# A change to a kernel

A Trainium2 kernel in raw Bass. Each change is traced through the code before it is run; then its result is given, and at the end why.

## The inputs

The reference program's inputs, by name, type and shape:

~~~text
x: float32 [32, 112, 512]
ctx_2048: float32 [32, 375, 512]
mask_BxS2_ik0: int32 [32, 375]
L0_attn_qkv: float32 [512, 1536]
L0_attn_o_proj: float32 [512, 512]
L0_attn_gamma: float32 [512]
L0_attn_beta: float32 [512]
L0_xattn_Wq: float32 [512, 512]
L0_xattn_bq: float32 [512]
L0_xattn_Wk: float32 [512, 512]
L0_xattn_bk: float32 [512]
L0_xattn_Wv: float32 [512, 512]
L0_xattn_bv: float32 [512]
L0_xattn_Wo: float32 [512, 512]
L0_xattn_bo: float32 [512]
L0_xattn_ln_gamma: float32 [512]
L0_xattn_ln_beta: float32 [512]
L0_xattn_residual_scale: float32 []
L0_ffn_w1: float32 [2048, 512]
L0_ffn_b1: float32 [2048]
L0_ffn_w2: float32 [512, 2048]
L0_ffn_b2: float32 [512]
~~~

## The kernel

This version passes the check below. Parts that the changes do not touch are left out, as marked.

~~~python
from contextlib import ExitStack
import concourse.bass as bass
from concourse import mybir
F32 = mybir.dt.float32
F32R = mybir.dt.float32r
BF16 = mybir.dt.bfloat16
I32 = mybir.dt.int32
ALU = mybir.AluOpType
ACT = mybir.ActivationFunctionType
AX_X = mybir.AxisListType.X
AX_XY = mybir.AxisListType.XY
B, S, D = 32, 112, 512
T = 375
TP = 376
P = 128
C = D // P
GB = 4
NG = B // GB
GT = GB * S
# ... lines 20 to 23 left out
HID = 2048
M = HID // P
EPS = 1e-5
QMAX = 127.0
QEPS = 1e-8
ROUND = 12582912.0
E50 = 5.184705528587072e21
EM50 = 1.9287498479639178e-22
XSCALE = float(HD) ** -0.5
ASCALE = float(D) ** -0.5
RES = 4
UT = 2
PASSES = ((0, 0), (0, 1), (1, 0))
LEFT = {}
def wait(eng, sem, value):
    if isinstance(value, int) and value <= 0:
        return
    eng.wait_ge(sem, value)
# ... lines 42 to 51 left out
class Names:
    def __init__(self, nc, ctx, tag):
        self.nc, self.ctx, self.tag = nc, ctx, tag
    def sb(self, name, shape, dt=F32):
        return self.ctx.enter_context(self.nc.sbuf_tensor(f"{self.tag}_{name}", shape, dt))
    def banks(self, name, n, dt=F32, width=512):
        return [self.ctx.enter_context(self.nc.psum_tensor(f"{self.tag}_{name}{i}", [P, width], dt)) for i in range(n)]
    def sem(self, name):
        if self.tag == "sa":
            LEFT.setdefault("counts", []).append(self.nc.alloc_semaphore(name=f"{self.tag}_{name}"))
            return LEFT["counts"][-1]
        return self.ctx.enter_context(self.nc.semaphore(f"{self.tag}_{name}"))
def row(ap, n=S):
    return ap.rearrange("(a d) -> a d", a=1).broadcast_to([n, ap.shape[0]])
def self_attention(nc, x, wqT, wkT, wvT, wo, gamma, beta, xwq, xbq, w1, w2, xw, ctxT, tokens, wraw, wA, wZ, wQ, w1q, w2q, sw1, sw2, x1_d, q_d):
# ... lines 67 to 71 left out
    LEFT.update(w1q=w1q, w2q=w2q, stays=stays, cx=[t[:, :, 0:TP] for t in xn], wo=(qraw, xw[2]), x1_out=x1_out, q_out=q_out, qb=qb)
    with ExitStack() as ctx:
# ... lines 74 to 94 left out
        st, mv, ve, rstd = (n.sb("st", [S, GB, 6]), n.sb("mv", [S, GB, 2]), n.sb("ve", [S, GB]), n.sb("rstd", [S, GB]))
# ... lines 96 to 104 left out
        stat, ve_ok, rstd_ok, xhat_ok = n.sem("stat"), n.sem("ve_ok"), n.sem("rstd_ok"), n.sem("xhat_ok")
# ... lines 106 to 122 left out
        LAST = NG - 1
# ... lines 124 to 129 left out
        def pieces(g):
            lo = g * GT % D
# ... lines 132 to 140 left out
        def _(sp):
# ... lines 142 to 153 left out
            def rows(g):
                sp.dma_start(own[g % 2][:, 0:tiles(g), :], x_t[:, tile0(g):tile0(g) + tiles(g), :]).then_inc(r_in[g % 2], 16)
# ... lines 156 to 255 left out
        def _(act):
# ... lines 257 to 260 left out
            def queries(g, chunks=range(C)):
                for c in chunks:
# ... lines 263 to 265 left out
                    bank = query_bank(g, c)
# ... lines 267 to 279 left out
            def turned(g):
                for c in range(C):
# ... lines 282 to 285 left out
                    nc.scalar.activation(xnT[:, c, :], bX[c][:, 0:GT], ACT.Identity,
                                         bias=bet[:, c:c + 1], scale=gam[:, c:c + 1]).then_inc(xnT_ok, 1)
            def mixed(g):
                for c in range(C):
                    act.wait_ge(ut_done, 4 * g + c + 1)
                    nc.scalar.activation(gT[:, c, :], bX[c][:, 0:GT], ACT.Identity,
                                         bias=bet[:, c:c + 1], scale=gam[:, c:c + 1]).then_inc(u32_ok, 1)
                    for at, size, to in pieces(g):
                        high = nc.scalar.activation(u[0][:, c, to:to + size], bX[c][:, at:at + size], ACT.Identity,
                                                    bias=bet[:, c:c + 1], scale=gam[:, c:c + 1])
# ... lines 296 to 339 left out
        def _(dve):
# ... lines 341 to 345 left out
            def statistics(g):
                if g == 0:
                    dve.wait_ge(x0_in, 16)
                else:
                    dve.wait_ge(x_in[g % 2], 16 * ((g + 1) // 2))
                for j in range(GB):
                    nc.vector.bn_stats(st[:, j, :], xh[g % 2][:, j, :]).then_inc(stat, 1)
                dve.wait_ge(stat, 8 * g + 4)
                dve.sem_inc(agg_go)
                for j in range(GB):
                    nc.vector.bn_aggr(mv[:, j, :], st[:, j, :]).then_inc(stat, 1)
                dve.wait_ge(stat, 8 * g + 8)
                nc.vector.tensor_scalar(ve[:], mv[:, :, 1], EPS, None, ALU.add).then_inc(ve_ok, 1)
# ... lines 359 to 399 left out
            def unit(g):
                par, pair = g % 2, g // 2
                nch = C if par == 0 else 1
                scale = sw1[:, pair * C:pair * C + C] if par == 0 else sw2[:, pair:pair + 1]
                tile = unit_rows(g)
                line = tile[:].rearrange("p c d -> p (c d)")
                rows = tile[:] if par == 0 else line
# ... lines 407 to 430 left out
            def split(g):
                wait(dve, g_done, 4 * g)
                for c in range(C):
# ... lines 434 to 436 left out
                    nc.vector.tensor_tensor(xn[1][:, c, :], xnT[:, c, :], xn[0][:, c, :].bitcast(F32),
                                            ALU.subtract).then_inc(xlo_ok, 1)
            def body(g):
# ... lines 440 to 449 left out
                if g == LAST:
                    dve.wait_ge(g_done, 4 * NG)
# ... lines 452 to 456 left out
                nc.vector.tensor_tensor(sc[:].rearrange("p b s -> p (b s)"), bS[0:S, 0:GT],
                                        causal[:].rearrange("p b s -> p (b s)"), ALU.add).then_inc(sc_ok, 1)
# ... lines 459 to 461 left out
                nc.vector.tensor_scalar(nbias[:], nmax[:], -ASCALE, None, ALU.mult).then_inc(nb_ok, 1)
# ... lines 463 to 467 left out
                for j in range(GB):
                    nc.vector.tensor_scalar(pr[:, j, :], pr[:, j, :], rinv[:, j:j + 1], None, ALU.mult).then_inc(pn_ok, 1)
# ... lines 470 to 515 left out
        def _(pe):
# ... lines 517 to 595 left out
            def body(g):
# ... lines 597 to 613 left out
                for part in (range(C - 1), range(C - 1, C)):
                    pe.wait_ge(g_ok, 4 * g + part[-1] + 1)
# ... lines 616 to 642 left out
            idle = xnT[:, 0, 0:D // 2].bitcast(BF16)
# ... lines 644 to 665 left out
def cross_attention(nc, ctxT, maskT, craw, w, bk, bv, bo, ln_gamma, ln_beta, rscale, x1_d, q_d, x2_d, x2_first, amax):
    later = ExitStack()
    x2_out = [later.enter_context(nc.semaphore(f"left_x2_out{p}")) for p in range(2)]
    LEFT.update(later=later, x2_out=x2_out)
    with ExitStack() as ctx:
        n = Names(nc, ctx, "xa")
        NT = B * S // P
# ... lines 673 to 678 left out
        identb, w1q, w2q = n.sb("identb", [P, P], BF16), LEFT["w1q"], LEFT["w2q"]
# ... lines 680 to 688 left out
        CR = 2
# ... lines 690 to 692 left out
        st, mv, ve, rstd, rr = n.sb("st", [P, 6]), n.sb("mv", [P, 2]), n.sb("ve", [P, 1]), n.sb("rstd", [P, 1]), n.sb("rr", [P, 1])
        ve2, rstd2, ve3, rstd3 = (n.sb(k, [P, 1]) for k in ("ve2", "rstd2", "ve3", "rstd3"))
        rows, top = n.sb("rows", [P, NT]), n.sb("top", [P, 1])
# ... lines 696 to 704 left out
        o_done, dl_ok, st_ok, mv_ok, ve_ok, rstd_ok, rr_ok = n.sem("o_done"), n.sem("dl_ok"), n.sem("st_ok"), n.sem("mv_ok"), n.sem("ve_ok"), n.sem("rstd_ok"), n.sem("rr_ok")
        x1b_ok, y_ok, y2_ok, st2_ok, mv2_ok, ve2_ok, rstd2_ok = n.sem("x1b_ok"), n.sem("y_ok"), n.sem("y2_ok"), n.sem("st2_ok"), n.sem("mv2_ok"), n.sem("ve2_ok"), n.sem("rstd2_ok")
# ... lines 707 to 722 left out
        def pieces(b):
            lo = b * S % (CR * P)
# ... lines 725 to 741 left out
        def _(sp):
# ... lines 743 to 755 left out
            sp.wait_ge(x1_out, 16 * NG)
            sp.dma_start(wraw_o[:], xwo).then_inc(wo_in, 16)
            sp.wait_ge(q_out, 16 * (NG + 1))
# ... lines 759 to 776 left out
        def _(pool):
            nc.gpsimd.memset(half[:], -0.5).then_inc(const_ok, 1)
            nc.gpsimd.memset(ones[:], 1.0).then_inc(const_ok, 1)
            pool.wait_ge(q_out, 16 * (NG + 1))
# ... lines 781 to 786 left out
            def x1_beta(t):
# ... lines 788 to 790 left out
                nc.gpsimd.tensor_tensor(x1[t % 2][:], x1[t % 2][:], bet[:], ALU.add).then_inc(x1b_ok, 1)
            def norm(t):
                pool.wait_ge(ve_ok, t + 1)
                nc.gpsimd.tensor_tensor(rstd[:], ve[:], half[:], ALU.pow).then_inc(rstd_ok, 1)
# ... lines 795 to 797 left out
            def body(b, par, pair):
                tail = tile_of(b - 1)
                for h in range(C):
                    if not (last(b) and h >= 2):
                        pool.wait_ge(pr_ok, 12 * b + 3 * h + 3)
                        wait(pool, ps_ok, 4 * b + h)
                        nc.gpsimd.tensor_tensor(psum01[:], third(h, 0), third(h, 1), ALU.add).then_inc(p01_ok, 1)
# ... lines 805 to 807 left out
                        nc.gpsimd.tensor_tensor(psum[:, :, value_columns(h)], psum01[:], third(h, 2), ALU.add).then_inc(ps_ok, 1)
# ... lines 809 to 820 left out
        def _(act):
# ... lines 822 to 827 left out
            def keys(b, m):
                act.wait_ge(k_done, 4 * b + m + 1)
                nc.scalar.activation(kf[:, m, :], bKV[0][:, 0:TP], ACT.Identity, bias=bkt[:, m:m + 1]).then_inc(k_ok, 1)
# ... lines 831 to 835 left out
            def attended_high(h):
                lo = (B - 1) * S % (CR * P)
                act.wait_ge(at_ok, 2 * (B - 1) + 1)
                act.wait_ge(o_done, NT - CR)
                nc.scalar.activation(cT[0][:, h, lo:lo + S], at[:, value_columns(h)], ACT.Identity, bias=bvt[:, h:h + 1]).then_inc(cthi_ok, 1)
# ... lines 841 to 845 left out
            def probabilities(b, block):
                act.wait_ge(sc_done, 3 * b + block + 1)
                for h, t, size, slot in score_pieces[block]:
# ... lines 849 to 851 left out
                    nc.scalar.activation(pr[h][:, :, t * S:(t + size) * S], bSC[0:TW, :, slot * S:(slot + size) * S], ACT.Exp,
                                         scale=XSCALE).then_inc(exp_ok, 1)
# ... lines 854 to 873 left out
            for i, ints, bank in w2_blocks:
                act.wait_ge(w2_turn, i + 1)
                nc.scalar.copy(ints, bank.rearrange("p (m o) -> p m o", m=M2)).then_inc(w2_ok, 1)
        @block.vector
        def _(dve):
            def split_low(b, par):
                dve.wait_ge(chi_ok, b)
                nc.vector.tensor_tensor(cx[par][1], craw, cx[par][0].bitcast(F32), ALU.subtract).then_inc(clo_ok, 1)
# ... lines 882 to 884 left out
            nc.vector.tensor_scalar(keep[:], keep[:], 0.5, E50, ALU.is_gt, ALU.mult).then_inc(top_ok, 1)
# ... lines 886 to 889 left out
            nc.vector.tensor_tensor(rs2[:], rs[:], rs[:], ALU.mult).then_inc(top_ok, 1)
            dve.wait_ge(top_ok, 5)
            def output_weights(c):
# ... lines 893 to 895 left out
                nc.vector.tensor_tensor(w["o"][1][:, c, :], wraw_o[:, c, :], w["o"][0][:, c, :].bitcast(F32), ALU.subtract).then_inc(wo_ok, 1)
            def high_part(b, h, at=at):
                for lo, size, to in pieces(b):
                    hi = nc.vector.tensor_scalar(cT[0][:, h, to:to + size], at[:, h % 2 * S + lo:h % 2 * S + lo + size], bvt[:, h:h + 1], None, ALU.add)
                hi.then_inc(cthi_ok, 1)
            def low_part(b, h, at=at):
                dve.wait_ge(cthi_ok, 4 * b + h + 1)
                for lo, size, to in pieces(b):
                    low = nc.vector.scalar_tensor_tensor(out=cT[1][:, h, to:to + size], in0=at[:, h % 2 * S + lo:h % 2 * S + lo + size],
                                                         scalar=bvt[:, h:h + 1], in1=cT[0][:, h, to:to + size].bitcast(F32),
                                                         op0=ALU.add, op1=ALU.subtract)
                low.then_inc(ctlo_ok, 1)
            def attended(b, p):
                q, bank = 2 * b + p, bPV[p]
                if first(b) and p == 0:
                    dve.wait_ge(q_out, 16 * (NG + 1))
                dve.wait_ge(sum_done, q + 1)
                nc.vector.reciprocal(rinv, bank[:, 2 * S:4 * S]).then_inc(ri_ok, 1)
                dve.wait_ge(ri_ok, q + 1)
                nc.vector.tensor_tensor(at, bank[:, 0:2 * S], rinv, ALU.mult).then_inc(at_ok, 1)
# ... lines 916 to 922 left out
            def attended_last():
# ... lines 924 to 927 left out
                def rest(h):
                    own = rinv[:, value_columns(h)]
                    dve.wait_ge(ri_ok, q + h)
                    nc.vector.tensor_tensor(own, pair_bank(B - 1, h)[:, value_columns(h)], own, ALU.mult).then_inc(at_ok, 1)
# ... lines 932 to 937 left out
                nc.vector.tensor_tensor(at, bPV[0][:, 0:2 * S], rinv, ALU.mult).then_inc(at_ok, 1)
# ... lines 939 to 945 left out
            def biased_norm1(t, st, mv):
                o = bKV[1][:, 0:D]
                dve.wait_ge(o_done, t + 1)
                nc.vector.bn_stats(st[:], o).then_inc(st_ok, 1)
                dve.wait_ge(st_ok, t + 1)
                dve.sem_inc(agg_go)
                nc.vector.bn_aggr(mv[:], st[:]).then_inc(mv_ok, 1)
                dve.wait_ge(mv_ok, t + 1)
                nc.vector.tensor_scalar(ve[:], mv[:, 1:2], rs2[:, 0:1], EPS, ALU.mult, ALU.add).then_inc(ve_ok, 1)
                dve.wait_ge(y2_ok, t)
                nc.vector.scalar_tensor_tensor(out=dl, in0=o, scalar=mv[:, 0:1], in1=gam[:], op0=ALU.subtract,
                                               op1=ALU.mult).then_inc(y_ok, 1)
            def result_sum(t):
                dve.wait_ge(rstd_ok, t + 1)
                nc.vector.tensor_tensor(rr[:], rstd[:], rs[:], ALU.mult).then_inc(rr_ok, 1)
                dve.wait_ge(rr_ok, t + 1)
                dve.wait_ge(y_ok, t + 1)
                dve.wait_ge(x1b_ok, t + 1)
                nc.vector.scalar_tensor_tensor(out=x1[t % 2][:], in0=dl, scalar=rr[:, 0:1], in1=x1[t % 2][:], op0=ALU.mult,
                                               op1=ALU.add).then_inc(y2_ok, 1)
            def result_moments(t, mv, ve2):
                dve.wait_ge(y2_ok, t + 1)
                nc.vector.bn_stats(st[:], x1[t % 2][:]).then_inc(st2_ok, 1)
                dve.wait_ge(st2_ok, t + 1)
                dve.sem_inc(agg_go)
                nc.vector.bn_aggr(mv[:], st[:]).then_inc(mv2_ok, 1)
                dve.wait_ge(mv2_ok, t + 1)
                nc.vector.tensor_scalar(ve2[:], mv[:, 1:2], EPS, None, ALU.add).then_inc(ve2_ok, 1)
            def result_norm(t, mv, rstd2):
                dve.wait_ge(rstd2_ok, t + 1)
                nc.vector.tensor_scalar(x1[t % 2][:], x1[t % 2][:], mv[:, 0:1], rstd2[:, 0:1], ALU.subtract, ALU.mult).then_inc(x2_ok, 1)
            def result_max(t):
                dve.wait_ge(x2_ok, t + 1)
                nc.vector.tensor_reduce(rows[:, t:t + 1], x1[t % 2][:], AX_X, ALU.max,
                                        apply_absolute_value=True).then_inc(amax_ok, 1)
            def tail1(t, mv=mv, st=st):
                if t == 0:
                    dve.wait_ge(small_in, 16 * NSMALL)
                    dve.wait_ge(q_out, 16 * (NG + 1))
                dve.wait_ge(o_done, t + 1)
                nc.vector.tensor_tensor(dl, bKV[1][:, 0:D], bot[:], ALU.add).then_inc(dl_ok, 1)
                dve.wait_ge(dl_ok, t + 1)
                nc.vector.bn_stats(st[:], dl).then_inc(st_ok, 1)
                dve.wait_ge(st_ok, t + 1)
                dve.sem_inc(agg_go)
                nc.vector.bn_aggr(mv[:], st[:]).then_inc(mv_ok, 1)
                dve.wait_ge(mv_ok, t + 1)
                nc.vector.tensor_scalar(ve[:], mv[:, 1:2], rs2[:, 0:1], EPS, ALU.mult, ALU.add).then_inc(ve_ok, 1)
                nc.vector.scalar_tensor_tensor(out=dl, in0=dl, scalar=mv[:, 0:1], in1=gam[:], op0=ALU.subtract,
                                               op1=ALU.mult).then_inc(y_ok, 1)
            def tail2(t):
                dve.wait_ge(rstd_ok, t + 1)
                nc.vector.tensor_tensor(rr[:], rstd[:], rs[:], ALU.mult).then_inc(rr_ok, 1)
                dve.wait_ge(rr_ok, t + 1)
                dve.wait_ge(y_ok, t + 1)
                dve.wait_ge(x1b_ok, t + 1)
                nc.vector.scalar_tensor_tensor(out=x1[t % 2][:], in0=dl, scalar=rr[:, 0:1], in1=x1[t % 2][:], op0=ALU.mult,
                                               op1=ALU.add).then_inc(y2_ok, 1)
                dve.wait_ge(y2_ok, t + 1)
                nc.vector.bn_stats(st[:], x1[t % 2][:]).then_inc(st2_ok, 1)
                dve.wait_ge(st2_ok, t + 1)
                dve.sem_inc(agg_go)
                nc.vector.bn_aggr(mv[:], st[:]).then_inc(mv2_ok, 1)
                dve.wait_ge(mv2_ok, t + 1)
                nc.vector.tensor_scalar(ve2[:], mv[:, 1:2], EPS, None, ALU.add).then_inc(ve2_ok, 1)
            def tail3(t):
                dve.wait_ge(rstd2_ok, t + 1)
                nc.vector.tensor_scalar(x1[t % 2][:], x1[t % 2][:], mv[:, 0:1], rstd2[:, 0:1], ALU.subtract, ALU.mult).then_inc(x2_ok, 1)
                dve.wait_ge(x2_ok, t + 1)
                nc.vector.tensor_reduce(rows[:, t:t + 1], x1[t % 2][:], AX_X, ALU.max,
# ... lines 1016 to 1019 left out
            def limits(b, block):
                for i, (h, t0, size, slot) in enumerate(score_pieces[block]):
# ... lines 1022 to 1024 left out
            def body(b, par, pair):
# ... lines 1026 to 1035 left out
                if last(b):
                    biased_norm1(tail, st, mv)
# ... lines 1038 to 1055 left out
            result_moments(NT - 1, mv, ve3)
# ... lines 1057 to 1059 left out
            nc.vector.tensor_reduce(top[:], rows[:, 0:NT - 1], AX_X, ALU.max).then_inc(top_ok, 1)
            dve.wait_ge(top_ok, 6)
            row_maxima(0, top)
            result_norm(NT - 1, mv, rstd3)
            result_max(NT - 1)
            dve.wait_ge(amax_ok, NT)
            row_maxima(2, rows[:, NT - 1:NT])
        @block.tensor
        def _(pe):
            def keys(b, par, m):
                wait(pe, k_ok, 4 * b + m)
                for c in range(C):
                    for k, (l, r) in enumerate(PASSES):
# ... lines 1073 to 1075 left out
            def values(b, par, t):
# ... lines 1077 to 1080 left out
                for c in range(C):
                    for k, (l, r) in enumerate(PASSES):
# ... lines 1083 to 1085 left out
            def output(b):
                t = tile_of(b)
                own = slice(t % CR * P, t % CR * P + P)
# ... lines 1089 to 1092 left out
                biased = t >= NT - 2
                if last(b):
                    pe.wait_ge(y_ok, t)
# ... lines 1096 to 1098 left out
                if biased:
                    pe.wait_ge(one_ok, 1)
                    nc.tensor.matmul(bKV[1][:, 0:D], one, bot[0:1, :], start=True, stop=False)
                for c in range(C):
                    if last(b):
                        pe.wait_ge(ctlo_ok, 4 * b + c + 1)
                    for k, (l, r) in enumerate(PASSES):
                        mm = nc.tensor.matmul(bKV[1][:, 0:D], cT[l][:, c, own], w["o"][r][:, c, :],
                                              start=c == 0 and k == 0 and not biased, stop=c == C - 1 and k == 2)
# ... lines 1108 to 1113 left out
            def attend(b, par, h):
                s, bank = 4 * b + h, pair_bank(b, h)
# ... lines 1116 to 1122 left out
                for t in range(TC):
                    for j in range(NJ):
                        mm = nc.tensor.matmul(bank[j * HD:(j + 1) * HD, value_columns(h)], v[par][:, t, h * P + j * HD:h * P + (j + 1) * HD],
# ... lines 1126 to 1138 left out
            def scores(b, par, block):
# ... lines 1140 to 1143 left out
                for i in range(TC + 1):
                    h, t = divmod((TC + 1) * block + i, TC)
                    for j in range(NJ):
                        own = slice(j * HD, (j + 1) * HD)
# ... lines 1148 to 1182 left out
            for i, ints, bank in w2_blocks:
                wait(pe, w2_ok, i - NJ + 1)
                for m in range(M2):
                    mm = nc.tensor.transpose(bank[:, m * P:(m + 1) * P], ints[:, m, :], identb[:])
# ... lines 1187 to 1190 left out
def ffn(nc, w1q, w2q, sw1, sw2, b1, b2, x2_d, x2_first, amax, h_d, out):
    with ExitStack() as ctx:
        n = Names(nc, ctx, "ff")
        HALF = RES * GT
        hr = n.sb("hr", [P, M, HALF])
        Q4, M2 = M // 4, M // 2
        hs = n.sb("hs", [P, 2, Q4 * GT])
        TU = UT * P
        NU = B * S // TU
# ... lines 1200 to 1210 stand in the diff
        hq = n.sb("hq", [P, 2, M, TU], BF16)
        W = Q4 * GT
        hqf = hq[:].rearrange("p u m t -> p (u m t)")
        ring = [hqf[:, 0:2 * W].bitcast(F32), hqf[:, 2 * W:4 * W].bitcast(F32), hs[:, 0, :], hs[:, 1, :]]
        b1t, b2t, s2 = n.sb("b1", [P, M]), n.sb("b2", [P, D]), n.sb("s2", [P, D])
        diag = s2[:].rearrange("p (c q) -> p c q", c=C)
        s1x = n.sb("s1x", [P, M])
        xm = n.sb("xm", [P, 4])
        spread = n.sb("spread", [P, P])
        hm, hx = n.sb("hm", [P, NG * 4 + 2]), n.sb("hx", [P, 4])
        warm = n.sb("warm", [P, 1])
# ... lines 1222 to 1228 stand in the diff
        small_in, b2_in, x_in = n.sem("small_in"), n.sem("b2_in"), [n.sem(f"x_in{p}") for p in range(2)]
        zero_ok, const_ok = n.sem("zero_ok"), n.sem("const_ok")
        xm_ok, xsp_ok, xt_all, xs_ok = n.sem("xm_ok"), n.sem("xsp_ok"), n.sem("xt_all"), n.sem("xs_ok")
        diag_ok, row_done, row_ok = n.sem("diag_ok"), n.sem("row_done"), n.sem("row_ok")
        xra_ok, xr_ok, xq_ok, xt_done, xqT_ok = n.sem("xra_ok"), n.sem("xr_ok"), n.sem("xq_ok"), n.sem("xt_done"), n.sem("xqT_ok")
# ... lines 1234 to 1243 stand in the diff
        block = ctx.enter_context(nc.Block())
        x_v = x2_d.rearrange("(g b) s d -> g s b d", b=GB)
        xr_v = x2_d.rearrange("b s d -> (b s) d").rearrange("(u j p) d -> u p j d", j=UT, p=P)
        out_v = out.rearrange("b s d -> (b s) d").rearrange("(u j p) d -> u p j d", j=UT, p=P)
        h_v = h_d.rearrange("g k p w -> (g k p w)").rearrange("(p m t) -> p m t", p=P, m=M)
        def last(g):
            return isinstance(g, int) and g == NG - 1
        def round_tokens(eng, on, g, par):
            wait(eng, x_in[par], 8 * (g - par) + (16 if par else 0))
            for j in range(GB):
                on.tensor_scalar(xt[par][:, j, :], xt[par][:, j, :], xm[0:S, 3:4], ROUND, ALU.mult, ALU.add).then_inc(xr_ok, 1)
            wait(eng, xt_done, 4 * g)
            for j in range(GB):
                eng.wait_ge(xr_ok, 4 * g + j)
                on.tensor_scalar(xq[:, j, :], xt[par][:, j, :], -ROUND, None, ALU.add).then_inc(xq_ok, 1)
        def hidden_part(u, lo, hi):
# ... lines 1260 to 1267 stand in the diff
            if stop - start > 4:
                with eng.Fori(start // 2 + 1, stop // 2) as g:
                    body(g * 2, 0)
                    body(g * 2 + 1, 1)
            else:
                for g in range(start + 2, stop):
                    body(g, g % 2)
        @block.sync
        def _(sp):
            def load_x(g, par):
                wait(sp, xq_ok, 4 * (g - 1))
                if g == 2:
                    sp.wait_ge(xqa_ok, len(OTHER))
                if g == NG - 1:
# ... lines 1282 to 1284 left out
            def spill(g, par):
                for k in range(4):
                    sp.wait_ge(h_ok, M * g + Q4 * (k + 1))
                    sp.dma_start(h_v[:, Q4 * k:Q4 * (k + 1), (g - RES) * GT:(g - RES + 1) * GT],
                                 ring[k].rearrange("p (m t) -> p m t", m=Q4)).then_inc(h_out[k], 16)
                    if k == 0 and g + 2 < NG:
                        load_x(g + 2, par)
            load_x(1, 1)
            sp.dma_start(b1t[:], b1).then_inc(small_in, 16)
# ... lines 1294 to 1303 stand in the diff
            def hidden_back(i):
                u, k = divmod(i, 4)
                if k == 0:
                    narrowed(sp, u)
                own = (slice(None), slice(Q4 * k, Q4 * (k + 1)), slice(u * TU, (u + 1) * TU))
# ... lines 1309 to 1316 stand in the diff
                    hidden_back(sent)
# ... lines 1318 to 1328 stand in the diff
                nc.gpsimd.memset(t[:], 0.0).then_inc(zero_ok, 1)
                pool.wait_ge(zero_ok, i + 1)
                nc.gpsimd.affine_select(out=t[:], in_=t[:], compare_op=ALU.not_equal, fill=1.0, base=0,
                                        pattern=[[-1, P]], channel_multiplier=1).then_inc(const_ok, 1)
                if i == 0:
                    nc.gpsimd.memset(magic[:], ROUND).then_inc(const_ok, 1)
                    nc.gpsimd.memset(minus[:], -ROUND).then_inc(const_ok, 1)
            nc.gpsimd.memset(ones[:], 1.0).then_inc(const_ok, 1)
            nc.gpsimd.memset(half[:], -0.5).then_inc(const_ok, 1)
            pool.wait_ge(const_ok, 6)
            pool.wait_ge(xs_ok, 3)
            pool.wait_ge(xq_ok, 4)
# ... lines 1341 to 1349 stand in the diff
                nc.gpsimd.tensor_scalar(nmean[:], mv[:, :, 0], -1.0, None, ALU.mult).then_inc(pow_ok, 1)
                nc.gpsimd.tensor_tensor(rstd[:, u % 3, :], ve[:], half[:, 0:UT], ALU.pow).then_inc(pow_ok, 1)
                pool.wait_ge(pow_ok, 2 * u + 2)
                nc.gpsimd.tensor_tensor(shift[:, u % 3, :], nmean[:], rstd[:, u % 3, :], ALU.mult).then_inc(rstd_ok, 1)
            def norm_last(u, j):
                pool.wait_ge(ve_ok, u + j + 1)
                if j == 0:
# ... lines 1357 to 1366 stand in the diff
                        norm_last(u, j)
        @block.scalar
        def _(act):
            act.wait_ge(const_ok, 3)
            nc.scalar.activation(warm[:], magic[:], ACT.Gelu)
            act.wait_ge(xs_ok, 2)
            for i, (j, cols) in enumerate(OTHER):
                nc.scalar.activation(xt[0][:, j, cols], xt[0][:, j, cols], ACT.Identity, bias=magic[0:S, 0:1], scale=xm[0:S, 3:4]).then_inc(xra_ok, 1)
                act.wait_ge(xra_ok, i + 1)
                nc.scalar.activation(xq[:, j, cols], xt[0][:, j, cols], ACT.Identity, bias=minus[0:S, 0:1]).then_inc(xqa_ok, 1)
# ... lines 1377 to 1383 left out
            def hidden(g, par, where):
                for k in range(4):
                    for m in range(Q4):
                        i = k * Q4 + m
                        act.wait_ge(h_done, M * g + i + 1)
                        if m == 0 and where is None:
                            wait(act, h_out[k], 16 * (g - RES))
                            wait(act, hm_ok, 4 * (g - 1) + k + 1 if g > RES else 0)
                        dst = hr[:, i, span(g * GT, GT)] if where else ring[k][:, m * GT:(m + 1) * GT]
                        nc.scalar.activation(dst, bF[i % 4][:, 0:GT], ACT.Gelu, bias=b1t[:, i:i + 1],
                                             scale=s1x[:, i:i + 1]).then_inc(h_ok, 1)
            groups(act, lambda g, par: hidden(g, par, True), 0, RES)
            groups(act, lambda g, par: hidden(g, par, None), RES, NG)
            def normalised(u):
                act.wait_ge(rstd_ok, u + 1)
                for j in range(UT):
                    nc.scalar.activation(acc[u % 3][:, j, :], acc[u % 3][:, j, :], ACT.Identity, bias=shift[:, u % 3, j:j + 1],
                                         scale=rstd[:, u % 3, j:j + 1]).then_inc(o_ok, 1)
# ... lines 1402 to 1410 stand in the diff
                if u >= NUH:
                    act.wait_ge(h_in[u - NUH], 16 * 4)
# ... lines 1413 to 1421 stand in the diff
            normalised(NU - 2)
        @block.vector
        def _(dve):
            nc.vector.tensor_reduce(xm[0:S, 0:1], amax[:], AX_X, ALU.max).then_inc(xm_ok, 1)
            dve.wait_ge(xm_ok, 1)
            nc.vector.tensor_copy(spread[0:S, :], xm[0:S, 0:1].broadcast_to([S, P])).then_inc(xsp_ok, 1)
            dve.wait_ge(xt_all, 1)
            nc.vector.tensor_reduce(xm[:, 1:2], bF[0][:, 0:S], AX_X, ALU.max).then_inc(xm_ok, 1)
            dve.wait_ge(xm_ok, 2)
            nc.vector.tensor_scalar(xm[:, 2:3], xm[:, 1:2], 1.0 / QMAX, QEPS, ALU.mult, ALU.max).then_inc(xs_ok, 1)
# ... lines 1432 to 1434 left out
            def absmax(g, par, where):
                for k in range(4):
                    if where:
                        dve.wait_ge(h_ok, M * g + Q4 * (k + 1))
                        nc.vector.tensor_reduce(hm[:, span(4 * g + k, 1)], hr[:, Q4 * k:Q4 * (k + 1), span(g * GT, GT)],
                                                AX_XY, ALU.max, apply_absolute_value=True).then_inc(hm_ok, 1)
                    src = ring[k]
                    ends = () if where else (2, 3, 4) if last(g) and k == 3 else (Q4,)
                    for i, (lo, hi) in enumerate(zip((0,) + ends, ends)):
                        dve.wait_ge(h_ok, M * g + Q4 * k + hi)
                        nc.vector.tensor_reduce(hm[:, span(4 * g + k + i, 1)], src[:, lo * GT:hi * GT], AX_X,
                                                ALU.max, apply_absolute_value=True).then_inc(hm_ok, 1)
                    if k == 1 and not last(g):
                        tokens(g + 1, 1 - par)
            def tokens(g, par):
                wait(dve, h_done, M * (g - 1))
# ... lines 1451 to 1453 left out
            for j, cols in FIRST:
                nc.vector.tensor_scalar(xt[0][:, j, cols], xt[0][:, j, cols], xm[0:S, 3:4], ROUND, ALU.mult, ALU.add).then_inc(xr_ok, 1)
            for i, (j, cols) in enumerate(FIRST):
                dve.wait_ge(xr_ok, i + 1)
                nc.vector.tensor_scalar(xq[:, j, cols], xt[0][:, j, cols], -ROUND, None, ALU.add).then_inc(xq_ok, 2 if i == 2 else 1)
            nc.vector.tensor_scalar(s1x[:], sw1[:], xm[:, 2:3], None, ALU.mult).then_inc(xs_ok, 1)
# ... lines 1460 to 1463 left out
            for c in range(C):
                nc.vector.tensor_scalar(diag[:, c, :], identf[:], sw2[:, c:c + 1], None, ALU.mult).then_inc(diag_ok, 1)
            groups(dve, lambda g, par: absmax(g, par, True), 0, RES)
            groups(dve, lambda g, par: absmax(g, par, None), RES, NG)
            dve.wait_ge(hm_ok, 4 * NG + 2)
            nc.vector.tensor_reduce(hx[:, 0:1], hm[:], AX_X, ALU.max).then_inc(xm_ok, 1)
            dve.wait_ge(xm_ok, 3)
            nc.vector.tensor_copy(spread[:], hx[:, 0:1].broadcast_to([P, P])).then_inc(hsp_ok, 1)
            dve.wait_ge(ht_all, 1)
            nc.vector.tensor_reduce(hx[:, 1:2], bF[1][:, 0:P], AX_X, ALU.max).then_inc(hall_ok, 1)
            dve.wait_ge(hall_ok, 1)
            nc.vector.tensor_scalar(hx[:, 2:3], hx[:, 1:2], 1.0 / QMAX, QEPS, ALU.mult, ALU.max).then_inc(hsc_ok, 1)
            dve.wait_ge(hsc_ok, 1)
# ... lines 1477 to 1492 stand in the diff
                wait(dve, y2_ok, i - 1)
                nc.vector.tensor_tensor(y[j], bF[i % 8][:, 0:D], s2[:], ALU.mult).then_inc(y_ok, 1)
# ... lines 1495 to 1503 stand in the diff
                for j in range(lo, hi):
                    nc.vector.bn_aggr(mv[:, j, :], st[:, j, :]).then_inc(mv_ok, 1)
                dve.wait_ge(mv_ok, UT * u + hi)
                nc.vector.tensor_scalar(ve[:, lo:hi], mv[:, lo:hi, 1], EPS, None, ALU.add).then_inc(ve_ok, 1)
            narrow(0)
            dve.wait_ge(row_ok, 1)
            nc.vector.tensor_scalar(s2[:], s2[:], hx[:, 2:3], None, ALU.mult).then_inc(hsc_ok, 1)
            narrow(1)
            dve.wait_ge(hsc_ok, 3)
            for u in range(NU - 1):
                residual(u, 0)
                residual(u, 1)
# ... lines 1516 to 1528 stand in the diff
                for _ in range(count):
                    nc.tensor.matmul(bF[3][:, 0:D], w1q[:, 0, 0:P], w1q[:, 0, 0:D], start=True, stop=True)
            idle(2)
            pe.wait_ge(const_ok, 1)
            def turn_block(c, j):
                return nc.tensor.transpose(turn[c][:, j * S:(j + 1) * S], xq[:, j, c * P:(c + 1) * P], ident[0:S, 0:S])
            def turned(g):
                pe.wait_ge(xq_ok, 4 * g + 4)
# ... lines 1537 to 1541 left out
            def turned_first():
                for j, sem, count in ((0, xq_ok, 1), (1, xq_ok, 2), (3, xqa_ok, 1), (2, xq_ok, 4)):
# ... lines 1544 to 1550 left out
            def layer1(g, par):
# ... lines 1552 to 1554 left out
                for m in range(M):
                    wait(pe, h_ok, M * g + m - 3)
                    for c in range(C):
                        if early and m == 0:
                            pe.wait_ge(xqT_ok if c < 2 else xqTa_ok, (1, 4, 1, 2)[c])
                        mm = nc.tensor.matmul(bF[m % 4][:, 0:GT], w1q[:, c, m * P:(m + 1) * P], xqT[par][:, c, :], start=c == 0, stop=c == C - 1)
# ... lines 1561 to 1564 left out
            nc.tensor.transpose(bF[0][:, 0:S], spread[0:S, :], identf[0:S, 0:S]).then_inc(xt_all, 1)
            idle(8)
            pe.wait_ge(const_ok, 6)
            turned_first()
            groups(pe, layer1, 0, NG - 2)
            layer1(NG - 2, 0)
            layer1(NG - 1, 1)
            pe.wait_ge(h_ok, M * NG - 3)
            pe.wait_ge(diag_ok, C)
            for c in range(C):
# ... lines 1575 to 1582 stand in the diff
                                          start=m == 0, stop=m == M - 1)
                if hi == M:
                    mm.then_inc(q_used, 1)
            pe.wait_ge(row_ok, 1)
            pe.wait_ge(hall_ok, 1)
            for i, (lo, hi) in enumerate(PIECES):
                pe.wait_ge(hq_ok[0], i + 1)
                for j in range(UT):
                    part(0, j, lo, hi)
            for u in range(1, NU):
# ... lines 1593 to 1599 stand in the diff
    x2_d = nc.dram_tensor("x2_scratch", [B, S, D], F32, kind="Internal").ap()
    h_d = nc.dram_tensor("h_scratch", [NG - RES, 4, P, M // 4 * GT], F32, kind="Internal").ap()
    weight = lambda ctx, name: [ctx.enter_context(nc.sbuf_tensor(f"{name}{i}", [P, C, D], F32R)) for i in range(2)]
    with ExitStack() as whole:
        w1q, w2q, sw1, sw2, amax = (whole.enter_context(nc.sbuf_tensor(name, shape, dt)) for name, shape, dt in (
            ("w1q", [P, C, HID], BF16), ("w2q", [P, M, D], BF16), ("sw1", [P, M], F32), ("sw2", [P, C], F32),
            ("amax", [S, B], F32)))
        tokens = whole.enter_context(nc.sbuf_tensor("tokens", [S, GB, D], F32))
        with ExitStack() as attention:
            wA, wZ, wQ = weight(attention, "wA"), weight(attention, "wZ"), weight(attention, "wQ")
            wraw = attention.enter_context(nc.sbuf_tensor("wraw", [P, C, D], F32))
            self_attention(nc, a["x"], a["wqT"], a["wkT"], a["wvT"], a["wo"], a["gamma"], a["beta"], a["xwq"], a["xbq"],
                           a["w1"], a["w2"], (a["xwk"], a["xwv"], a["xwo"]), a["ctxT"], tokens, wraw, wA, wZ, wQ, w1q, w2q, sw1, sw2, x1_d, q_d)
            cross_attention(nc, a["ctxT"], a["maskT"], wraw[:, :, 0:TP], {"k": wA, "v": wZ, "o": wQ}, a["xbk"], a["xbv"], a["xbo"],
                            a["ln_gamma"], a["ln_beta"], a["rscale"], x1_d, q_d, x2_d, tokens, amax)
        ffn(nc, w1q, w2q, sw1, sw2, a["b1"], a["b2"], x2_d, tokens, amax, h_d, out)
# ... lines 1616 to 1651 left out
~~~

## The check

Each version is built for the chip and then run in the instruction-level simulator with its race detector on. The run must end, and the outputs must be finite and agree with the reference within bounds. A version can fail by a data race, a semaphore race, a deadlock, NaN or inf, wrong values, a read of memory that it has not written, or a refusal by the build. The simulator fills memory that was never written with NaN and refuses most reads of bytes that still belong to an earlier tile.

## Change 1, to the kernel above

~~~diff
--- before.py
+++ after.py
@@ -1200,11 +1200,14 @@
         NUH = HALF // TU
         acc = [w1q[:, p, :].bitcast(F32).rearrange("p (j d) -> p j d", j=UT) for p in range(3)]
         MA = 10
-        PIECES = ((0, 1), (1, 2), (2, 4), (4, 8), (8, 12), (12, 16))
+        PIECES = ((0, 1), (1, 2), (2, 4), (8, 12), (4, 8), (12, 16))
+        OWN = (0, 3)
+        NACT = len(PIECES) - len(OWN)
         ident, identf, ones = n.sb("ident", [P, P], BF16), n.sb("identf", [P, P]), n.sb("ones", [P, P])
         xt1 = n.sb("xt1", [P, GB, D])
         xt = [x2_first, xt1[0:S]]
-        xr = [xt1[:, UT * p:UT * p + UT, :] for p in range(2)]
+        XR = 4
+        xr = [xt1[:, UT * p:UT * p + UT, :] for p in range(2)] + [hs[:, p, 0:UT * D].rearrange("p (j d) -> p j d", j=UT) for p in range(2)]
         xqs = n.sb("xqs", [P, GB * D], BF16)
         xq = xqs[0:S].rearrange("s (b d) -> s b d", b=GB)
         xqT = [n.sb(f"xqT{p}", [P, C, GT], BF16) for p in range(2)]
@@ -1222,7 +1225,7 @@
         magic, minus, half = n.sb("magic", [P, 1]), n.sb("minus", [P, 1]), n.sb("half", [P, GB])
         both = xqs[:].bitcast(F32)
         y = [both[:, 0:D], both[:, D:2 * D]]
-        st, mv, ve, rstd = n.sb("st", [P, UT, 6]), n.sb("mv", [P, UT, 2]), n.sb("ve", [P, UT]), n.sb("rstd", [P, 3, UT])
+        st, mv, ve, rstd = n.sb("st", [P, UT + 1, 6]), n.sb("mv", [P, UT, 2]), n.sb("ve", [P, UT]), n.sb("rstd", [P, 3, UT])
         nmean, shift = n.sb("nmean", [P, UT]), n.sb("shift", [P, 3, UT])
         bF = n.banks("bF", 8)
         turn = [bF[4 + k][:].bitcast(BF16) for k in range(C)]
@@ -1234,10 +1237,13 @@
         xqa_ok, xqTa_ok = n.sem("xqa_ok"), n.sem("xqTa_ok")
         FIRST = ((0, slice(0, D)), (1, slice(0, D)), (2, slice(0, D // 2)))
         OTHER = ((3, slice(0, D)), (2, slice(D // 2, D)))
+        SIDES = (slice(0, D // 2), slice(D // 2, D))
+        LAST = ((0, slice(0, D)), (1, SIDES[0]), (1, SIDES[1]))
         h_done, h_ok, hm_ok, h_out = n.sem("h_done"), n.sem("h_ok"), n.sem("hm_ok"), [n.sem(f"h_out{k}") for k in range(4)]
         hsp_ok, ht_all, hall_ok, hsc_ok = n.sem("hsp_ok"), n.sem("ht_all"), n.sem("hall_ok"), n.sem("hsc_ok")
+        hown_ok = n.sem("hown_ok")
         h_in, hrnd_ok, hq_ok = [n.sem(f"h_in{i}") for i in range(NUH)], n.sem("hrnd_ok"), [n.sem(f"hq_ok{i}") for i in range(2)]
-        q_used, x2_in = n.sem("q_used"), [n.sem(f"x2_in{p}") for p in range(2)]
+        q_used, x2_in = n.sem("q_used"), [n.sem(f"x2_in{p}") for p in range(XR)]
         y_ok, y2_ok, st_ok, mv_ok, ve_ok, rstd_ok, o_ok, o_out = (n.sem("y_ok"), n.sem("y2_ok"), n.sem("st_ok"), n.sem("mv_ok"),
                                                                    n.sem("ve_ok"), n.sem("rstd_ok"), n.sem("o_ok"), [n.sem(f"o_out{p}") for p in range(3)])
         x2b_ok, pow_ok, o_last = n.sem("x2b_ok"), n.sem("pow_ok"), n.sem("o_last")
@@ -1260,8 +1266,8 @@
             i = u % NUH
             return hr[:, lo:hi, i * TU:(i + 1) * TU]
         def narrowed(eng, u):
-            eng.wait_ge(hq_ok[0], u + len(PIECES))
-            wait(eng, hq_ok[1], u)
+            eng.wait_ge(hq_ok[0], u + len(PIECES) + 1)
+            wait(eng, hq_ok[1], u - 1)
         def groups(eng, body, start, stop):
             for g in range(start, min(start + 2, stop)):
                 body(g, g % 2)
@@ -1294,10 +1300,16 @@
             sp.dma_start(b2t[:], row(b2, P)).then_inc(b2_in, 16)
             for g in range(2, RES + 2):
                 load_x(g, g % 2)
-            groups(sp, spill, RES, NG)
+            def rows(u):
+                sp.dma_start(xr[u % XR], xr_v[u]).then_inc(x2_in[u % XR], 16)
+            groups(sp, spill, RES, NG - 1)
+            sp.wait_ge(xq_ok, 4 * NG)
+            rows(0)
+            rows(1)
+            spill(NG - 1, (NG - 1) % 2)
             for k in range(4):
                 sp.wait_ge(h_out[k], 16 * (NG - RES))
-            sp.wait_ge(xq_ok, 4 * NG)
+            sp.wait_ge(hm_ok, 4 * NG + 2)
             def results(u):
                 sp.wait_ge(o_ok, UT * u + UT)
                 sp.dma_start(out_v[u], acc[u % 3]).then_inc(o_out[u % 3], 16)
@@ -1309,8 +1321,9 @@
                 sp.dma_start(hr[own], h_v[own]).then_inc(h_in[u], 16)
             sent = 0
             for u in range(NU):
-                wait(sp, y2_ok, UT * (u - 1))
-                sp.dma_start(xr[u % 2], xr_v[u]).then_inc(x2_in[u % 2], 16)
+                if u + 2 < NU:
+                    wait(sp, y2_ok, UT * (u - 1))
+                    rows(u + 2)
                 if u >= 3:
                     results(u - 3)
                 while sent < min(4 * NUH, (5 * u + 6) // 2):
@@ -1318,11 +1331,11 @@
                     sent += 1
             results(NU - 3)
             results(NU - 2)
-            for j in range(UT):
-                sp.wait_ge(o_last, j + 1)
-                sp.dma_start(out_v[NU - 1][:, j], acc[(NU - 1) % 3][:, j]).then_inc(o_out[(NU - 1) % 3], 16)
+            for i, (j, cols) in enumerate(LAST):
+                sp.wait_ge(o_last, i + 1)
+                sp.dma_start(out_v[NU - 1][:, j, cols], acc[(NU - 1) % 3][:, j, cols]).then_inc(o_out[(NU - 1) % 3], 16)
             for p in range(3):
-                sp.wait_ge(o_out[p], 16 * len(range(p, NU, 3)) + (16 * (UT - 1) if p == (NU - 1) % 3 else 0))
+                sp.wait_ge(o_out[p], 16 * len(range(p, NU, 3)) + (16 * (len(LAST) - 1) if p == (NU - 1) % 3 else 0))
         @block.gpsimd
         def _(pool):
             for i, t in enumerate((identf, ident)):
@@ -1341,9 +1354,9 @@
             for g in range(1, NG):
                 round_tokens(pool, nc.gpsimd, g, g % 2)
             def biased(u):
-                pool.wait_ge(x2_in[u % 2], 16 * (u // 2) + 16)
+                pool.wait_ge(x2_in[u % XR], 16 * (u // XR) + 16)
                 for j in range(UT):
-                    nc.gpsimd.tensor_tensor(xr[u % 2][:, j, :], xr[u % 2][:, j, :], b2t[:], ALU.add).then_inc(x2b_ok, 1)
+                    nc.gpsimd.tensor_tensor(xr[u % XR][:, j, :], xr[u % XR][:, j, :], b2t[:], ALU.add).then_inc(x2b_ok, 1)
             def norm(u):
                 pool.wait_ge(ve_ok, u + 1)
                 wait(pool, o_ok, UT * (u - 2))
@@ -1357,10 +1370,12 @@
                     pool.wait_ge(o_ok, UT * (u - 2))
                 nc.gpsimd.tensor_tensor(rstd[:, u % 3, j:j + 1], ve[:, j:j + 1], half[:, 0:1], ALU.pow).then_inc(rstd_ok, 1)
             pool.wait_ge(b2_in, 16)
-            biased(0)
+            for u in range(3):
+                biased(u)
             for u in range(NU):
+                if u + 3 < NU:
+                    biased(u + 3)
                 if u < NU - 1:
-                    biased(u + 1)
                     norm(u)
                 else:
                     for j in range(UT):
@@ -1402,9 +1417,10 @@
             act.wait_ge(row_done, 1)
             nc.scalar.copy(s2[:], bF[0][:, 0:D]).then_inc(row_ok, 1)
             act.wait_ge(hsc_ok, 2)
-            for lo, hi in PIECES:
-                h = hidden_part(0, lo, hi)
-                nc.scalar.activation(h, h, ACT.Identity, bias=magic[:, 0:1], scale=hx[:, 3:4]).then_inc(hrnd_ok, 1)
+            for i, (lo, hi) in enumerate(PIECES):
+                if i not in OWN:
+                    h = hidden_part(0, lo, hi)
+                    nc.scalar.activation(h, h, ACT.Identity, bias=magic[:, 0:1], scale=hx[:, 3:4]).then_inc(hrnd_ok, 1)
             for k in range(2):
                 act.wait_ge(h_out[k], 16 * (NG - RES))
             for u in range(1, NU):
@@ -1413,9 +1429,10 @@
                 for lo, hi in ((0, MA), (MA, M)):
                     h = hidden_part(u, lo, hi)
                     nc.scalar.activation(h, h, ACT.Identity, bias=magic[:, 0:1], scale=hx[:, 3:4]).then_inc(hrnd_ok, 1)
-                act.wait_ge(hrnd_ok, len(PIECES) + 2 * u)
-                wait(act, q_used, 2 * (u - 2) + 2)
-                nc.scalar.activation(hq[:, u % 2, MA:M, :], hidden_part(u, MA, M), ACT.Identity, bias=minus[:, 0:1]).then_inc(hq_ok[1], 1)
+                if u > 1:
+                    act.wait_ge(hrnd_ok, NACT + 2 * u)
+                    wait(act, q_used, 2 * (u - 2) + 2)
+                    nc.scalar.activation(hq[:, u % 2, MA:M, :], hidden_part(u, MA, M), ACT.Identity, bias=minus[:, 0:1]).then_inc(hq_ok[1], 1)
                 if u >= 3:
                     normalised(u - 3)
             normalised(NU - 3)
@@ -1477,16 +1494,29 @@
             nc.vector.reciprocal(hx[:, 3:4], hx[:, 2:3]).then_inc(hsc_ok, 1)
             for k in range(2):
                 dve.wait_ge(h_out[k], 16 * (NG - RES))
+            def magic_own(i):
+                h = hidden_part(0, *PIECES[OWN[i]])
+                nc.vector.tensor_scalar(h, h, hx[:, 3:4], ROUND, ALU.mult, ALU.add).then_inc(hown_ok, 1)
             def narrow(u):
                 if u == 0:
+                    dve.wait_ge(hsc_ok, 2)
+                    magic_own(0)
                     for i, (lo, hi) in enumerate(PIECES):
-                        dve.wait_ge(hrnd_ok, i + 1)
+                        if i in OWN:
+                            dve.wait_ge(hown_ok, OWN.index(i) + 1)
+                        else:
+                            dve.wait_ge(hrnd_ok, i if i < OWN[1] else i - 1)
                         nc.vector.tensor_scalar(hq[:, 0, lo:hi, :], hidden_part(0, lo, hi), -ROUND, None,
                                                 ALU.add).then_inc(hq_ok[0], 1)
+                        if i == 1:
+                            magic_own(1)
                     return
-                dve.wait_ge(hrnd_ok, len(PIECES) + 2 * u - 1)
+                dve.wait_ge(hrnd_ok, NACT + 2 * u - 1)
                 wait(dve, q_used, 2 * (u - 2) + 2)
                 nc.vector.tensor_scalar(hq[:, u % 2, 0:MA, :], hidden_part(u, 0, MA), -ROUND, None, ALU.add).then_inc(hq_ok[0], 1)
+                if u == 1:
+                    dve.wait_ge(hrnd_ok, NACT + 2 * u)
+                    nc.vector.tensor_scalar(hq[:, u % 2, MA:M, :], hidden_part(u, MA, M), -ROUND, None, ALU.add).then_inc(hq_ok[0], 1)
             def residual(u, j):
                 i = UT * u + j
                 dve.wait_ge(q_used, i + 1)
@@ -1495,9 +1525,27 @@
                 dve.wait_ge(x2b_ok, i + 1)
                 dve.wait_ge(y_ok, i + 1)
                 wait(dve, o_out[u % 3], 16 * (u // 3))
-                nc.vector.tensor_tensor(acc[u % 3][:, j, :], y[j], xr[u % 2][:, j, :], ALU.add).then_inc(y2_ok, 1)
+                nc.vector.tensor_tensor(acc[u % 3][:, j, :], y[j], xr[u % XR][:, j, :], ALU.add).then_inc(y2_ok, 1)
                 dve.wait_ge(y2_ok, i + 1)
                 nc.vector.bn_stats(st[:, j, :], acc[u % 3][:, j, :]).then_inc(st_ok, 1)
+            def last_side(k):
+                u, cols, bank = NU - 1, SIDES[k], bF[(UT * NU - 1 + k) % 8]
+                i = UT * u + 1
+                dve.wait_ge(q_used, i + 1 + k)
+                wait(dve, y2_ok, i - 1)
+                nc.vector.tensor_tensor(y[1][:, cols], bank[:, 0:D // 2], s2[:, cols], ALU.mult).then_inc(y_ok, 1)
+                dve.wait_ge(x2b_ok, i + 1)
+                dve.wait_ge(y_ok, i + 1 + k)
+                dve.wait_ge(o_out[u % 3], 16 * (u // 3))
+                nc.vector.tensor_tensor(acc[u % 3][:, 1, cols], y[1][:, cols], xr[u % XR][:, 1, cols], ALU.add).then_inc(y2_ok, 1)
+                dve.wait_ge(y2_ok, i + 1 + k)
+                nc.vector.bn_stats(st[:, 1 + k, :], acc[u % 3][:, 1, cols]).then_inc(st_ok, 1)
+            def statistics_last():
+                dve.wait_ge(st_ok, UT * NU + 1)
+                dve.wait_ge(rstd_ok, NU - 1)
+                nc.vector.bn_aggr(mv[:, 1, :], st[:, 1:3, :].rearrange("p k s -> p (k s)")).then_inc(mv_ok, 1)
+                dve.wait_ge(mv_ok, UT * NU)
+                nc.vector.tensor_scalar(ve[:, 1:2], mv[:, 1:2, 1], EPS, None, ALU.add).then_inc(ve_ok, 1)
             def statistics(u, lo, hi):
                 dve.wait_ge(st_ok, UT * u + hi)
                 wait(dve, rstd_ok, u)
@@ -1516,13 +1564,15 @@
                 statistics(u, 0, UT)
                 if u + 2 < NU:
                     narrow(u + 2)
-            for j in range(UT):
-                residual(NU - 1, j)
-                statistics(NU - 1, j, j + 1)
-            for j in range(UT):
+            residual(NU - 1, 0)
+            statistics(NU - 1, 0, 1)
+            last_side(0)
+            last_side(1)
+            statistics_last()
+            for j, cols in LAST:
                 dve.wait_ge(rstd_ok, NU + j)
-                nc.vector.tensor_scalar(acc[(NU - 1) % 3][:, j, :], acc[(NU - 1) % 3][:, j, :], mv[:, j, 0:1], rstd[:, (NU - 1) % 3, j:j + 1],
-                                        ALU.subtract, ALU.mult).then_inc(o_last, 1)
+                nc.vector.tensor_scalar(acc[(NU - 1) % 3][:, j, cols], acc[(NU - 1) % 3][:, j, cols], mv[:, j, 0:1],
+                                        rstd[:, (NU - 1) % 3, j:j + 1], ALU.subtract, ALU.mult).then_inc(o_last, 1)
         @block.tensor
         def _(pe):
             def idle(count):
@@ -1575,8 +1625,10 @@
                 mm = nc.tensor.matmul(bF[0][:, c * P:(c + 1) * P], ones[:], diag[:, c, :], start=True, stop=True)
             mm.then_inc(row_done, 1)
             pe.wait_ge(h_ok, M * NG)
+            idle(6)
             pe.wait_ge(hsp_ok, 1)
             nc.tensor.transpose(bF[1][:, 0:P], spread[:], identf[:]).then_inc(ht_all, 1)
+            idle(6)
             def part(u, j, lo, hi):
                 for m in range(lo, hi):
                     mm = nc.tensor.matmul(bF[(UT * u + j) % 8][:, 0:D], hq[:, u % 2, m, j * P:(j + 1) * P], w2q[:, m, :],
@@ -1593,7 +1645,15 @@
                 wait(pe, y_ok, UT * (u - 4) + UT)
                 narrowed(pe, u)
                 for j in range(UT):
-                    part(u, j, 0, M)
+                    if u == NU - 1 and j == 1:
+                        pe.wait_ge(y_ok, UT * NU - 7)
+                        for k in range(2):
+                            for m in range(M):
+                                mm = nc.tensor.matmul(bF[(UT * NU - 1 + k) % 8][:, 0:D // 2], hq[:, u % 2, m, P:2 * P], w2q[:, m, SIDES[k]],
+                                                      start=m == 0, stop=m == M - 1)
+                            mm.then_inc(q_used, 1)
+                    else:
+                        part(u, j, 0, M)
 def build(nc, a, out):
     x1_d = nc.dram_tensor("x1_scratch", [B, S, D], F32, kind="Internal").ap()
     q_d = nc.dram_tensor("q_scratch", [2, B, P, C, S], F32, kind="Internal").ap()
~~~

### Trace

1. The diff, hunk by hunk.
- PIECES is reordered; OWN and NACT (=4) are new; xr grows to four slots, two of them in `hs`.
- `st` gets a third row.
- SIDES, LAST and `hown_ok` are new; x2_in gets four semaphores.
- `narrowed` thresholds change.
- SP: rows(0) and rows(1) go before spill(7); a wait on hm_ok is added; rows(u+2) moves ahead; the last stores become three.
- Pool: `biased` runs three units ahead, modulo 4.
- ACT: only the non-OWN pieces of unit 0; no narrowing at u=1.
- DVE: `magic_own`, new `narrow` branches, `last_side`, `statistics_last`, LAST loop.
- PE: two idle(6); unit 13's j=1 is split over banks 3 and 4.

Constants: NG=8, GT=448, NU=14, NUH=7, M=16, UT=2.

2. New xr slots. hs row = 4*448 = 1792 fp32, and a slot takes 1024, so it fits. xr[2] and xr[3] overlay ring[2] and ring[3]. Could rows(2) overwrite hidden data still in use? The other readers are the spills and DVE's absmax. SP waits `h_out[k], 16 * (NG - RES)` = 64 for all four k, which is spills g=4..7. It then waits `hm_ok, 4 * NG + 2` = 34. The reductions give 4 per group for seven groups, and 3+3 for the last (k=3 has ends 2,3,4), so 34 is the full count. ACT's writes precede those through h_ok. The overlay is ordered.

3. rows(0) and rows(1) into xt1. These were issued after all spills before; now they precede spill(7). xt1 is read by Pool for odd g. xq_ok is 1+1+2 for g=0 and 4 for each of g=1..7, total 32 = 4*NG, so that wait covers round_tokens(7). Does the wait block SP for ever? round_tokens(7) needs x_in, loaded at spill(5), and xt_done 28, the turns of g=0..6. Hidden group 7 needs h_out 48, which spills 4..6 give; `groups(sp, spill, RES, NG - 1)` runs 4, 5, then 6. Nothing under this wait needs spill(7).

4. Slot reuse. At SP trip u, rows(u+2) overwrites the slot of unit u-2 after y2_ok >= 2(u-1), meaning units 0..u-2 are summed. u=2: y2 >= 2, unit 0. u=11: y2 >= 20, units 0..9, and slot 13%4=1 held unit 9. Pool's bias add on the old unit precedes the sum through x2b_ok. x2_in[u%4] waits 16*(u//4)+16; the next DMA on that semaphore starts only after the previous one was consumed, so partial counts cannot mix.

5. Does Pool stall against SP? norm(u) now follows biased(u+3), whose load is issued at SP trip u+1 after y2_ok >= 2u, units 0..u-1. Their DVE work needs rstd_ok through statistics(u-1), i.e. norm(u-2). For u=0: rows(3) comes after hidden_back(0..2), which needs hq_ok[0] >= 7. That is narrow(1)'s first part, free of Pool. For u=3: trip 3 loads unit 5, stores unit 0 and sends i=8, needing narrow(2), in DVE trip 0. Trip 10 stores unit 7 and sends the last part i=27 (slot 6); ACT's trip 13 needs it, while ACT's normalised(7) comes at trip 10. No cycle appears.

6. `narrowed`. hq_ok[0]: six for unit 0, two for unit 1 (7, 8), one for each later unit. hq_ok[1]: first at u=2. For u=0 the wait is 7, stricter than necessary; u=1: 8 and none, both halves; u=2: 9 and 1; u=13: 20 and 12. Each matches. Each semaphore has one incrementing engine.

7. Unit 0 pieces. ACT rounds indices 1,2,4,5 with hrnd 1..4. DVE waits: i=0 hown 1; i=1 hrnd 1; i=2 hrnd 2; i=3 hown 2 (magic_own(1) was issued after i=1); i=4 hrnd 3, (4,8); i=5 hrnd 4. ACT and DVE pieces are disjoint. `hx[:, 3:4]` is read after `hsc_ok, 2`, the reciprocal. In-place fp32 tensor_scalar on one identical pattern is legal; the product is rounded before ROUND is added, at most a tie-level difference. PE follows the same PIECES order: m=0 starts first, hi==M comes last, so start, stop and q_used hold.

8. Unit 1. DVE waits hrnd 5 and then 6 = NACT+2. ACT at u=2 waits 8, its own second part. DVE writes hq slot 1, which overlays part of ring[0] and ring[1], after its own h_out waits and hm_ok 34. ACT still waits h_out[0..1] before its own hq writes. Slot hr[1] is reloaded only after narrowed(1) = 8.

9. PE idles. They write bF[3] and read w1q[:,0]. Gelu of the last m%4=3 is done by `h_ok, M * NG`. The second idle(6) still runs before any later user of bank 3; DVE reads bF[1] then, another bank. acc[0] overlays w1q[:,0], first written after q_used >= 1, from a later matmul; the Trainium skill says matmuls complete in program order. No hazard.

10. Unit 13, j=1. Banks (27+k)%8 = 3, 4. The entry wait y_ok >= 20 frees i=19 (bank 3). Bank 4 held i=20, needing y_ok >= 21 = 28-7: the printed wait. Each side writes 256 columns with start at m=0. q_used: 26 for units 0..12, 27, then 28 and 29; last_side waits 28+k. DVE reads bank 3 while PE writes bank 4, so no collision.

11. last_side counts, i=27. y2_ok >= 26 frees y[1], last read at i=25. y_ok 28, 29; y2_ok 28, 29; x2b_ok 28; o_out[1] >= 64 = units 1,4,7,10. xr[13%4=1][:,1,cols] is read, and unit 13 is the slot's last load. st_ok: 27+2 = 29 = UT*NU+1. mv_ok: 26, 27, 28. ve_ok: 14, 15, matching norm_last's u+j+1. `rstd_ok, NU - 1` protects ve and mv from norm(12). bn_aggr reads st[:,1:3,:] as 12 contiguous values, two equal-count records, both written.

12. LAST loop: rstd_ok 14, 15, 15; o_last 1..3. Three DMAs cover j=0 and both halves of j=1. Final count for p=1: 5*16+16*2 = 112, against 4+3 DMAs = 112. p=0 and p=2 are unchanged.

13. Growth is 24 bytes per partition and three semaphores, too small for a full sum. OWN, SIDES and LAST are defined before use. The lines left out of `layer1` and `tokens` do not bear on these counts.

14. Weighing: the riskiest new access is rows(2) and rows(3) into `hs`, closed by the SP waits on h_out and on `hm_ok, 4 * NG + 2`. Next is bank 4 at the end, closed by `y_ok, UT * NU - 7`. No open fault remains. The forecast is a pass, the residual risk being an unseen line or the 12-wide bn_aggr.

Verdict before the run: it passes the check (chance of passing: 90 in 100).

### Result

The version passed the check. It also gave the right result on a Trainium2 chip.

## Why change 1 passed

A near version failed with a semaphore race:

~~~text
SemaphoreRace: Activation (I-16325) increments semaphore 142:ff_hq_ok1 from 1 to 2 and is not ordered after SP (I-15682)'s wait for it >= 1, which can be met by DVE (I-16620) (incremented it to 1) and also by this update: on hardware the wait may pass after either.
~~~

From that version to this one:

~~~diff
--- before.py
+++ after.py
@@ -1242,6 +1242,6 @@
         h_done, h_ok, hm_ok, h_out = n.sem("h_done"), n.sem("h_ok"), n.sem("hm_ok"), [n.sem(f"h_out{k}") for k in range(4)]
         hsp_ok, ht_all, hall_ok, hsc_ok = n.sem("hsp_ok"), n.sem("ht_all"), n.sem("hall_ok"), n.sem("hsc_ok")
+        hown_ok = n.sem("hown_ok")
         h_in, hrnd_ok, hq_ok = [n.sem(f"h_in{i}") for i in range(NUH)], n.sem("hrnd_ok"), [n.sem(f"hq_ok{i}") for i in range(2)]
-        hown_ok = n.sem("hown_ok")
         q_used, x2_in = n.sem("q_used"), [n.sem(f"x2_in{p}") for p in range(XR)]
         y_ok, y2_ok, st_ok, mv_ok, ve_ok, rstd_ok, o_ok, o_out = (n.sem("y_ok"), n.sem("y2_ok"), n.sem("st_ok"), n.sem("mv_ok"),
@@ -1267,6 +1267,6 @@
             return hr[:, lo:hi, i * TU:(i + 1) * TU]
         def narrowed(eng, u):
-            eng.wait_ge(hq_ok[0], u + len(PIECES))
-            wait(eng, hq_ok[1], u)
+            eng.wait_ge(hq_ok[0], u + len(PIECES) + 1)
+            wait(eng, hq_ok[1], u - 1)
         def groups(eng, body, start, stop):
             for g in range(start, min(start + 2, stop)):
@@ -1517,5 +1517,5 @@
                 if u == 1:
                     dve.wait_ge(hrnd_ok, NACT + 2 * u)
-                    nc.vector.tensor_scalar(hq[:, u % 2, MA:M, :], hidden_part(u, MA, M), -ROUND, None, ALU.add).then_inc(hq_ok[1], 1)
+                    nc.vector.tensor_scalar(hq[:, u % 2, MA:M, :], hidden_part(u, MA, M), -ROUND, None, ALU.add).then_inc(hq_ok[0], 1)
             def residual(u, j):
                 i = UT * u + j
~~~

The riskiest place is the handoff of unit 1. DVE now narrows both halves of it, because ACT skips its part (`if u > 1:`), while ACT narrows the upper half from unit 2 on.

In the near version DVE's second half of unit 1 incremented `hq_ok[1]`, and `narrowed` waited for it with `wait(eng, hq_ok[1], u)`. The message names DVE raising `ff_hq_ok1` to 1, Activation raising it from 1 to 2, and an SP wait for >= 1. That wait is `narrowed(sp, 1)`, the only place where SP waits for 1 on this semaphore, and the ACT update is unit 2's, the first that ACT makes. ACT's update waits only for `hrnd_ok` 8 and `q_used` 2, and neither follows SP's wait or DVE's increment to 1. The rule behind the message: a later increment that is ordered neither after a wait nor after the increments that the wait counts must not also be able to meet it.

The passing version sends that increment to `hq_ok[0]`, so DVE alone raises `hq_ok[0]` and ACT alone raises `hq_ok[1]`. Unit 0 brings `hq_ok[0]` to 6, unit 1 brings it to 8, and each later unit adds 1 to each semaphore. `u + len(PIECES) + 1` therefore asks for 8 at unit 1 and 9 at unit 2. `wait(eng, hq_ok[1], u - 1)` asks for nothing at unit 1 and for 1 at unit 2. Unit 1 no longer depends on ACT's count.

The trace in hindsight. The forecast was right. Step 6 decided it: it recounts both semaphores and notes one incrementing engine for each, which is exactly what the near version broke. Step 8 has a false clause: "hq slot 1, which overlays part of ring[0] and ring[1]". Slot 1 is bf16 elements 4096 to 8191 of `hqf`; `ring[0]` is 0 to 3583 and `ring[1]` is 3584 to 7167, so slot 1 touches only `ring[1]`. The waits quoted there cover it all the same. The result settles the doubts of step 14: the 12-value `bn_aggr` built and gave right values in the simulator and on the chip. Step 13 set aside left-out lines of `layer1` and `tokens`.

To carry over. When one unit's work moves from one engine to another, recount each completion semaphore by incrementing engine. Check that a later unit's increment from the other engine cannot meet the wait meant for the moved work, unless it is ordered after that wait or after the increments that the wait counts.
